# A change to a kernel

A Trainium2 kernel in raw Bass. Each change is traced through the code before it is run; then its result is given, and at the end why.

## The inputs

The reference program's inputs, by name, type and shape:

~~~text
x: float32 [8, 256, 256]
ctx_1024: float32 [8, 256, 256]
mask_1x1xSxS2_ik0: int32 [1, 1, 256, 256]
L0_xattn_Wq: float32 [256, 256]
L0_xattn_bq: float32 [256]
L0_xattn_Wk: float32 [256, 256]
L0_xattn_bk: float32 [256]
L0_xattn_Wv: float32 [256, 256]
L0_xattn_bv: float32 [256]
L0_xattn_Wo: float32 [256, 256]
L0_xattn_bo: float32 [256]
L0_ffn_gate_w: float32 [256, 8]
L0_ffn_w1: float32 [8, 256, 512]
L0_ffn_b1: float32 [8, 512]
L0_ffn_ln1_g: float32 [8, 512]
L0_ffn_ln1_b: float32 [8, 512]
L0_ffn_w2: float32 [8, 512, 256]
L0_ffn_b2: float32 [8, 256]
L0_ffn_ln_g: float32 [256]
L0_ffn_ln_b: float32 [256]
L1_xattn_Wq: float32 [256, 256]
L1_xattn_Wk: float32 [256, 256]
L1_xattn_Wv: float32 [256, 256]
L1_xattn_Wu: float32 [256, 256]
L1_xattn_bu: float32 [256]
L1_ffn_wg: float32 [32, 256]
L1_ffn_w1: float32 [32, 256, 256]
L1_ffn_w2: float32 [32, 256, 256]
L1_ffn_w3: float32 [32, 256, 256]
L1_ffn_sw1: float32 [256, 256]
L1_ffn_sw2: float32 [256, 256]
L1_ffn_sw3: float32 [256, 256]
~~~

## The kernel

This version passes the check below. Parts that the changes do not touch are left out, as marked.

~~~python
import numpy as np
import concourse.bass as bass
from concourse import mybir
from contextlib import ExitStack
fp32 = mybir.dt.float32
fp32r = mybir.dt.float32r
bf16 = mybir.dt.bfloat16
int32 = mybir.dt.int32
ALU = mybir.AluOpType
ACT = mybir.ActivationFunctionType
AX = mybir.AxisListType
P = 128
B, S, D = 8, 256, 256
N = B * S
NT = N // P
TB = S // P
KT = D // P
# ... lines 18 to 28 stand in the diff
TILES0 = N * K0 // P + E0 - 1 + 1
E1, K1, H1 = 32, 4, 256
# ... lines 31 to 33 left out
CAP = int(1.25 * N * K1 / E1)
SLOTS1 = E1 * CAP
SLOT_TILES = [(s, min(P, CAP - s)) for s in range(0, CAP, P)]
class Program:
# ... lines 38 to 45 left out
    def sem(self, name):
        if name not in self.sems:
            self.sems[name] = self.stack.enter_context(self.nc.semaphore(name))
        return self.sems[name]
    def pool_dma_sem(self, name):
        return self.lasting.enter_context(self.nc.semaphore(name))
    def renew_semaphores(self):
        sems = list(self.sems.values())
        def clear(engine, n):
            for sem in sems[n::5]:
                engine.sem_clear(sem)
# ... lines 57 to 74 left out
    def sb(self, name, shape, dtype):
        size = int(np.prod(shape[1:])) * (2 if dtype == bf16 else 4)
        at = self.top
        self.top = (at + size + 31) // 32 * 32
        assert self.top <= self.limit, (name, self.top)
# ... lines 80 to 87 stand in the diff
    c["x"] = p.sb("x_res", [P, NT, D], fp32)
# ... lines 89 to 97 stand in the diff
    c["mask_qk"] = p.sb("mask_qk", [P, TB, S], bf16)
    c["mask_kq"] = p.sb("mask_kq", [P, TB, S], bf16)
    c["minus_half"] = p.sb("minus_half", [P, NT], fp32)
    c["zero_row"] = p.sb("zero_row", [P, D], fp32)
# ... lines 102 to 114 stand in the diff
            nc.gpsimd.memset(c["ident"][:], 0.0).then_inc(ident_zero, 1)
            nc.gpsimd.memset(c["identb"][:], 0.0).then_inc(ident_zero, 1)
            nc.gpsimd.memset(c["zero_row"][:], 0.0).then_inc(made, 1)
            pool.wait_ge(ident_zero, 2)
            for n in ("ident", "identb"):
# ... lines 120 to 126 left out
class KeysAndValues:
    STORES = 3 * 16
    def __init__(self, p, c, l):
# ... lines 130 to 132 left out
        self.kk = [p.sb(f"k_parts{l}{u}", [P, 2, KT, S], fp32r) for u in (0, 1)]
        self.vv = [p.sb(f"v_ones{l}{u}", [P, TB, H, HV], fp32) for u in (0, 1)]
# ... lines 135 to 142 stand in the diff
        self.emptied = p.sem(f"kv_emptied{l}")
        self.stored = [p.sem(f"kv_stored{l}{u}") for u in (0, 1)]
# ... lines 145 to 147 left out
    def begin_act(self, act):
        for u in (0, 1):
            act.sem_inc(self.stored[u], self.STORES)
    def begin_dve(self, dve):
        for u in (0, 1):
            self.nc.vector.memset(self.vv[u][:, :, :, DH:DH + 1], 1.0).then_inc(self.ones, 1)
            self.nc.vector.memset(self.vv[u][:, :, :, DH + 1:HV], 0.0).then_inc(self.ones, 1)
# ... lines 155 to 157 left out
        sp.wait_ge(self.projected, b * 2 + 2)
        sp.dma_start(self.ctx[u][:], self.d["ctx"][bass.ds(b, 1)].rearrange("o p k t -> p (o k) t")).then_inc(self.ctx_loaded[u], 16)
# ... lines 160 to 169 stand in the diff
    def project(self, pe, b, u):
        nc, c, l, ctx = self.nc, self.c, self.l, self.ctx[u]
        pe.wait_ge(self.ctx_loaded[u], use_of(b, u) * 16 + 16)
# ... lines 173 to 179 left out
        for t in range(TB):
            for k in range(KT):
                last = nc.tensor.matmul(self.ps_v[u][:, t], ctx[:, k, t * P:(t + 1) * P], c[f"wv{l}"][:, k],
                                        start=k == 0, stop=k == KT - 1)
        last.then_inc(self.projected, 1)
    def high(self, act, b, u):
        nc, c = self.nc, self.c
        act.wait_ge(self.stored[u], (use_of(b, u) + 1) * self.STORES)
# ... lines 188 to 194 left out
    def low(self, dve, b, u):
        nc, c = self.nc, self.c
        dve.wait_ge(self.stored[u], (use_of(b, u) + 1) * self.STORES)
# ... lines 198 to 201 left out
                ins = nc.vector.scalar_tensor_tensor(self.kk[u][:, 1, m], self.ps_k[u][:, m], c["bk0"][:, m:m + 1],
                                                     high, ALU.add, ALU.subtract)
# ... lines 204 to 207 left out
        for t in range(TB):
            heads = self.ps_v[u][:, t].rearrange("p (h e) -> p h e", h=H)
            if self.l == 0:
                ins = nc.vector.tensor_tensor(self.vv[u][:, t, :, 0:DH], heads,
                                              c["bv0"][:].rearrange("p (h e) -> p h e", h=H), ALU.add)
            else:
                ins = nc.vector.tensor_copy(self.vv[u][:, t, :, 0:DH], heads)
        ins.then_inc(self.emptied, 1)
class Queries:
    def __init__(self, p, c, l):
        nc = self.nc = p.nc
        self.c, self.l, self.X = c, l, c["x"]
# ... lines 220 to 223 left out
        self.xnt = [p.sb(f"xnt{l}{u}", [P, KT, S], fp32) for u in (0, 1)]
        self.qq = [p.sb(f"q_parts{l}{u}", [P, 2, KT, S], fp32r) for u in (0, 1)]
# ... lines 226 to 232 stand in the diff
        self.q_done, self.q_high, self.q_low = p.sem(f"q_done{l}"), p.sem(f"q_high{l}"), p.sem(f"q_low{l}")
        self.stored = [p.sem(f"q_stored{l}{u}") for u in (0, 1)]
# ... lines 235 to 260 left out
                ins = nc.vector.scalar_tensor_tensor(self.qq[u][:, 1, m], self.ps_q[u][:, m], self.c["bq0"][:, m:m + 1],
                                                     high, ALU.add, ALU.subtract)
# ... lines 263 to 270 left out
    def begin_act(self, act):
        act.sem_inc(self.xt_copied, 2)
        for u in (0, 1):
            act.sem_inc(self.stored[u], 32)
# ... lines 275 to 290 left out
    def copy(self, act, b, u):
        act.wait_ge(self.xt_done, b + 3)
        act.wait_ge(self.q_done, b + 1)
        self.nc.scalar.activation(self.xnt[u][:], self.ps_t[u][:], ACT.Copy).then_inc(self.xt_copied, 1)
    def high(self, act, b, u):
        nc = self.nc
        act.wait_ge(self.q_done, b + 3)
        act.wait_ge(self.stored[u], use_of(b, u) * 32 + 32)
        for m in range(KT):
            if self.l == 0:
                ins = nc.scalar.activation(self.qq[u][:, 0, m], self.ps_q[u][:, m], ACT.Identity, bias=self.c["bq0"][:, m:m + 1])
            else:
                ins = nc.scalar.activation(self.qq[u][:, 0, m], self.ps_q[u][:, m], ACT.Copy)
        ins.then_inc(self.q_high, 1)
# ... lines 305 to 311 stand in the diff
            sp.wait_ge(self.stored[u], (B // 2 + 1) * 32)
def on(engine, step):
    return lambda b, u: step(engine, b, u)
def first_projections(p, c):
# ... lines 316 to 321 stand in the diff
    x_stats = p.sem("x_stats_done")
# ... lines 323 to 328 stand in the diff
        @block.gpsimd
        def _(pool):
            q.invert(pool, 1, range(NT))
        @block.tensor
# ... lines 333 to 353 stand in the diff
            kv.begin_dve(dve)
            q.begin_dve(dve)
            dve.wait_ge(c["x_loaded"], 16)
            for t in range(NT):
# ... lines 358 to 365 stand in the diff
            in_steps(dve, B, [(0, on(dve, q.norm)), (0, on(dve, kv.low)), (2, on(dve, q.low))])
# ... lines 367 to 386 stand in the diff
    O = p.sb(f"attn{l}", [P, TB, D], fp32)
# ... lines 388 to 400 stand in the diff
    scored = p.sem(f"scored{l}")
# ... lines 402 to 423 stand in the diff
    def exists(b, ahead):
        return not isinstance(b, int) or 0 <= b + ahead < B
    def each_batch(engine, f):
        f(0, 0)
        f(1, 1)
        with engine.Fori(0, B // 2 - 2) as i:
# ... lines 430 to 433 left out
    with nc.Block() as block:
        @block.gpsimd
        def _(pool):
            nc.gpsimd.memset(QS[0][32:64].bitcast(fp32), 0.0).then_inc(first_set, 1)
            nc.gpsimd.memset(QS[0][ROW_PAD:STACK].bitcast(fp32), 0.0).then_inc(first_set, 1)
            nc.gpsimd.memset(KS[0][ROW_PAD:STACK].bitcast(fp32), 1.0).then_inc(first_set, 1)
            nc.gpsimd.memset(QS[1][32:64].bitcast(fp32), 0.0).then_inc(stacks_set, 1)
            nc.gpsimd.memset(QS[1][ROW_PAD:STACK].bitcast(fp32), 0.0).then_inc(stacks_set, 1)
            nc.gpsimd.memset(KS[1][32:64].bitcast(fp32), 0.0).then_inc(stacks_set, 1)
            nc.gpsimd.memset(KS[1][ROW_PAD:STACK].bitcast(fp32), 1.0).then_inc(stacks_set, 1)
# ... lines 444 to 446 left out
            def batch(b, u):
# ... lines 448 to 453 left out
                if exists(b, -1):
# ... lines 455 to 457 left out
                if exists(b, -2) and l == 1:
# ... lines 459 to 465 left out
                pool.wait_ge(R.xn_kept, B + 2)
# ... lines 467 to 502 stand in the diff
            if fill:
                sp.wait_ge(c["filled"], B * c["FILLS"] * 16)
        @block.tensor
        def _(pe):
            pe.sem_inc(mixed, 2 * H)
            pe.sem_inc(vt_turned, 2)
            def score(b, u, n):
# ... lines 510 to 545 stand in the diff
                    pe.wait_ge(o_scaled, b + 1)
                    pe.wait_ge(x_added, b + 1)
                for qt in range(TB):
                    last = nc.tensor.transpose(ps_o[:, qt, g * P:(g + 1) * P], VT[:, g % 2, qt * P:(qt + 1) * P], c["ident"][:])
                last.then_inc(vt_turned, 1)
# ... lines 551 to 557 stand in the diff
                                                   c["ident"][:])
                last.then_inc(o_turned, 1)
            def project(b):
                pe.wait_ge(ot_copied, b + 1)
                for t in range(TB):
                    for k in range(KT):
                        last = nc.tensor.matmul(ps_y[:, t], OT[:, k, t * P:(t + 1) * P], c[f"wo{l}"][:, k],
# ... lines 565 to 595 stand in the diff
                            turn_mixed(b - 1, G - 1)
                        if h == TURN_O:
                            if exists(b, -2):
                                pe.wait_ge(R.exp_done, b * TB)
                            turn_o(b - 1)
                        if h == PROJECT:
                            project(b - 1)
# ... lines 603 to 609 stand in the diff
            pe.wait_ge(R.exp_done, B * TB)
            turn_o(B - 1)
            project(B - 1)
            R.count(pe, B - 2, ps_m)
            R.turn(pe, B - 1, 1, ps_m)
            R.logits(pe, B - 1, ps_m)
            pe.wait_ge(R.exp_done, (B + 1) * TB)
            R.count(pe, B - 1, ps_m)
        @block.vector
        def _(dve):
            dve.sem_inc(reduced, 2)
            dve.sem_inc(o_scaled, 1)
# ... lines 622 to 638 stand in the diff
                nc.vector.reciprocal(RINV[:], sums[:, :, :, DH]).then_inc(rinv_done, 1)
            def normalise(b, t):
                dve.wait_ge(rinv_done, b + 1)
                ins = nc.vector.tensor_tensor(O[:, t].rearrange("p (h e) -> p h e", h=H), sums[:, t, :, 0:DH],
                                              RINV[:, t].unsqueeze(2).broadcast_to([P, H, DH]), ALU.mult)
                if t == TB - 1:
                    ins.then_inc(o_scaled, 1)
            def add(b):
                dve.wait_ge(bias_added, b * TB + TB)
                dve.wait_ge(y_done, b + 1)
                at = X[:, bass.ds(b * TB, TB), :]
# ... lines 650 to 652 left out
                R.stats(dve, b, t)
# ... lines 654 to 668 stand in the diff
                                R.choose(dve, b - 2, parts.pop(0))
                    for part in parts:
                        R.choose(dve, b - 2, part)
                    if exists(b, -1):
                        if h == NORMALISE:
                            invert(b - 1)
                        if h > NORMALISE and h - NORMALISE <= TB:
                            normalise(b - 1, h - NORMALISE - 1)
                        if h == ADD:
                            add(b - 1)
                        if h > ADD and h - ADD <= TB:
                            stats(b - 1, h - ADD - 1)
                        if h == R_NORM - 1:
# ... lines 682 to 707 left out
        def _(act):
            act.sem_inc(probs_done, 2)
            act.sem_inc(vt_copied, 1)
            R.begin_act(act)
            def copy_mixed(b, g):
                act.wait_ge(mixed, b * H + (g + 1) * HQ + 2 * H)
                act.wait_ge(vt_turned, b * G + g + 1)
                nc.scalar.activation(VT[:, g % 2], ps_v[:, 0:S], ACT.Copy).then_inc(vt_copied, 1)
            def copy_o(b):
                act.wait_ge(o_turned, b + 1)
                nc.scalar.activation(OT[:].rearrange("p k t -> p (k t)"), ps_m[:], ACT.Copy).then_inc(ot_copied, 1)
            def batch(b, u):
                for h in range(H):
# ... lines 721 to 728 stand in the diff
                    if exists(b, -2):
                        if h == R_COPY:
                            R.copy_turned(act, b - 2, ps_m)
                        if h == R_EXP:
                            R.exp(act, b - 2, ps_m)
                    if h == COPY_O and exists(b, -1):
                        copy_o(b - 1)
            each_batch(act, batch)
            copy_mixed(B - 1, G - 1)
            R.copy_turned(act, B - 2, ps_m)
            R.exp(act, B - 2, ps_m)
            copy_o(B - 1)
            R.copy_turned(act, B - 1, ps_m)
            R.exp(act, B - 1, ps_m)
    psum.close()
def in_steps(engine, n, stages, unroll=2):
    most = max(lag for lag, _ in stages)
    first = (most + unroll - 1) // unroll
    last = n // unroll
# ... lines 748 to 762 left out
    c["before"] = p.sb("before", [P, P], bf16)
# ... lines 764 to 789 left out
class Routing:
    def __init__(self, p, c, l, E, K):
        nc = p.nc
        self.nc, self.c, self.l, self.E, self.K = nc, c, l, E, K
        self.X = c["x"]
# ... lines 795 to 849 left out
        self.places_read = p.sem(f"m{l}_places_read")
        self.slots_done = p.sem(f"m{l}_slots_done")
        self.STEPS = 13 if l == 0 else 26
    def begin_dve(self, dve):
        dve.sem_inc(self.xn_done, 1)
        dve.sem_inc(self.step, self.STEPS)
        self.nc.vector.memset(self.carry[:], 0.0).then_inc(self.places_read, 1)
# ... lines 857 to 898 left out
    def turn(self, pe, r, u, bank):
        pe.wait_ge(self.xn_done, r + 2)
        pe.wait_ge(self.places_read, r + 1)
# ... lines 902 to 906 left out
    def copy_turned(self, act, r, bank):
# ... lines 908 to 911 left out
        self.nc.scalar.activation(self.xnt[:].rearrange("p k t -> p (k t)"), bank[:], ACT.Copy).then_inc(self.xt_copied, 1)
# ... lines 913 to 922 left out
    def top(self, dve, r, bank):
        dve.wait_ge(self.logits_done, r + 2)
        dve.wait_ge(self.exp_done, r * TB + TB)
        self.nc.vector.tensor_reduce(self.ntop[:], bank[:, 0:TB * self.E].rearrange("p (t e) -> p t e", t=TB), AX.X, ALU.max,
                                     negate=True).then_inc(self.top_done, 1)
# ... lines 928 to 933 left out
    def chain(self, dve, r):
# ... lines 935 to 937 left out
        def ready():
            dve.wait_ge(self.step, (r + 1) * self.STEPS + self.done)
        return then, ready
    def choose(self, dve, r, part):
# ... lines 942 to 1008 left out
        if part == 8:
            ready()
            with nc.allow_low_precision(reason="the sums are 0 or 1"):
                nc.vector.tensor_reduce(self.M[:].rearrange("p t e -> p (t e)"), self.hot[:].rearrange("p k t e -> p (t e) k"),
                                        AX.X, ALU.add).then_inc(self.chosen, 1)
# ... lines 1014 to 1027 left out
        nc.tensor.matmul(bank[:, 0:TB * E], self.c["before"][:], self.M[:].rearrange("p t e -> p (t e)"), start=True, stop=False)
# ... lines 1029 to 1034 left out
    def place(self, dve, r, u, bank):
# ... lines 1036 to 1038 left out
        dve.wait_ge(self.places_read, r + 1)
# ... lines 1040 to 1043 left out
        nc.vector.tensor_tensor(self.carry[:], self.carry[:], bank[:, TB * E:(TB + 1) * E], ALU.add)\
            .then_inc(self.places_read, 1)
# ... lines 1046 to 1082 left out
def place_first(p, c):
    nc = p.nc
    E, K = E0, K0
    SLOT = c["slot"] = p.sb("slot0", [P, K, NT], int32)
# ... lines 1087 to 1108 left out
    with nc.Block() as block:
# ... lines 1110 to 1124 left out
        def _(pe):
# ... lines 1126 to 1128 left out
            nc.tensor.transpose(ps_ln[:], ln_rows[:], c["ident"][0:2 * E0 * HT0, 0:2 * E0 * HT0]).then_inc(ln_turned, 1)
# ... lines 1130 to 1136 left out
        def _(dve):
            done = [0]
            def then(ins):
                ins.then_inc(step, 1)
                done[0] += 1
                dve.wait_ge(step, done[0])
# ... lines 1143 to 1172 left out
def experts_first(p, c):
# ... lines 1174 to 1189 left out
    psum = ExitStack()
# ... lines 1191 to 1200 left out
    with nc.Block() as block:
# ... lines 1202 to 1210 left out
        def _(pe):
# ... lines 1212 to 1215 left out
            def turn_x(j, u):
                pe.wait_ge(x_loaded[u], use_of(j, u, NB) * 16 + 16)
                pe.wait_ge(x_copied, j + 1)
                for k in range(KT):
                    last = nc.tensor.transpose(ps_x[u % 2][:, k * P:(k + 1) * P], xg[u][:, k * P:(k + 1) * P], c["ident"][:])
# ... lines 1221 to 1233 left out
                    last = nc.tensor.transpose(ps_t[u % 2][:, k * P:(k + 1) * P], hs[u][:, k * P:(k + 1) * P], c["ident"][:])
# ... lines 1235 to 1245 left out
        def _(act):
            act.sem_inc(x_copied, 2)
            act.sem_inc(h_gelu, 2)
            def copy_x(j, u):
                act.wait_ge(x_turned, j + 1 + NB)
                act.wait_ge(h_made, j + 1)
                nc.scalar.activation(xt[u % 2][:].rearrange("p k t -> p (k t)"), ps_x[u % 2][:, 0:D], ACT.Copy).then_inc(x_copied, 1)
# ... lines 1253 to 1267 left out
        def _(dve):
# ... lines 1269 to 1287 left out
            def bias_y(j, u):
                e = dve.value_load(TE[0:1, bass.ds(j, 1)], min_val=0, max_val=E0 - 1)
                dve.wait_ge(y_made, j + 3)
                dve.wait_ge(y_stored[u], use_of(j, u, NB) * 16 + 16)
# ... lines 1292 to 1301 left out
def use_of(j, u, buffers=2):
    return (j - u) // buffers
def combine_first(p, c):
    nc = p.nc
    X, XN, W, SLOT = c["x"], c["xn"], c["weight"], c["slot"]
# ... lines 1307 to 1320 left out
    loaded = p.sem("ln_loaded")
# ... lines 1322 to 1324 left out
    normed, scaled, added = p.sem("f_normed"), p.sem("f_scaled"), p.sem("f_added")
    done, done_stats = p.sem("x_mixture_added"), p.sem("x_new_stats")
    with nc.Block() as block:
        @block.sync
        def _(sp):
            for buf, n in zip(gb, ("ln_g", "ln_b")):
                sp.dma_start(buf[:], across_partitions(p.dram["m0_" + n], D)).then_inc(loaded, 16)
# ... lines 1332 to 1362 left out
        def _(dve):
            dve.wait_ge(loaded, 32)
# ... lines 1365 to 1381 left out
            def norm(t):
                dve.wait_ge(rstd_done, t + 1)
                nc.vector.tensor_scalar(f[t % NF][:], f[t % NF][:], mv[:, t % NF, 0:1], rs[:, t % NF:t % NF + 1],
                                        ALU.subtract, ALU.mult).then_inc(normed, 1)
            def scale(t):
                dve.wait_ge(normed, t + 1)
                nc.vector.tensor_tensor(f[t % NF][:], f[t % NF][:], gb[0][:], ALU.mult).then_inc(scaled, 1)
            def add(t):
                dve.wait_ge(scaled, t + 1)
                nc.vector.tensor_tensor(f[t % NF][:], f[t % NF][:], X[:, t], ALU.add).then_inc(added, 1)
            def shift(t):
                dve.wait_ge(added, t + 1)
                nc.vector.tensor_tensor(X[:, t], f[t % NF][:], gb[1][:], ALU.add).then_inc(done, 1)
            def new_stats(t):
                dve.wait_ge(done, t + 1)
                nc.vector.bn_stats(c["stats"][:, t], X[:, t]).then_inc(done_stats, 1)
# ... lines 1398 to 1418 left out
class Gated:
    def __init__(self, p):
# ... lines 1421 to 1428 left out
        self.psum = ExitStack()
        self.ps_a, self.ps_b, self.ps_y = (self.psum.enter_context(nc.psum_tensor(f"ps_m1{n}", [P, 2, 512], fp32)) for n in "aby")
        self.shared_loaded, self.shared_high, self.shared_low = (p.sem("shared_w_" + n) for n in ("loaded", "high", "low"))
# ... lines 1432 to 1469 left out
    def high_x(self, act, item, u, x, n):
        act.wait_ge(self.up_made, (item + 1) * HT1)
        self.nc.scalar.activation(self.xp[0][u][:, :, 0:n], x, ACT.Copy).then_inc(self.x_high, 1)
# ... lines 1473 to 1477 left out
    def high_gated(self, act, item, u, n):
        act.wait_ge(self.down_made, item - 1 + self.NB)
        act.wait_ge(self.gated, (item + 3) * HT1)
        self.nc.scalar.activation(self.gp[0][u][:, :, 0:n], self.gt[u][:, :, 0:n], ACT.Copy).then_inc(self.g_high, 1)
# ... lines 1482 to 1491 left out
    def low_gated(self, dve, item, u, n):
        dve.wait_ge(self.g_high, item + 1)
        self.nc.vector.tensor_tensor(self.gp[1][u][:, :, 0:n], self.gt[u][:, :, 0:n], self.gp[0][u][:, :, 0:n].bitcast(fp32),
                                     ALU.subtract).then_inc(self.g_low, 1)
def experts_second(p, c, R, F):
# ... lines 1497 to 1508 left out
    psum = ExitStack()
# ... lines 1510 to 1515 left out
    with nc.Block() as block:
# ... lines 1517 to 1537 left out
        def _(pool):
            R.scatter(pool, B - 1, (B - 1) % 2)
            pool.sem_inc(w_low, 2 * NB)
            def split(e, u):
# ... lines 1542 to 1545 left out
                nc.gpsimd.tensor_tensor(dnw[1][u][:], w[u][:, 2], dnw[0][u][:].bitcast(fp32), ALU.subtract).then_inc(w_low, 1)
# ... lines 1547 to 1551 left out
        def _(pe):
            F.begin_pe(pe)
            pe.sem_inc(x_turned, NB)
            def turn(e, u):
                pe.wait_ge(x_loaded[u], use_of(e, u, NB) * 32 + 32)
# ... lines 1557 to 1570 left out
        def _(act):
# ... lines 1572 to 1574 left out
            def high_weights(e, u):
                act.wait_ge(w_loaded[u], use_of(e, u, NB) * 48 + 48)
                act.wait_ge(F.up_made, (e + 1) * HT1)
                nc.scalar.activation(upw[0][u % 2][:], w[u][:, 0:2], ACT.Copy).then_inc(w_high, 1)
                act.wait_ge(F.down_made, e + 1)
                nc.scalar.activation(dnw[0][u][:], w[u][:, 2], ACT.Copy).then_inc(w_high, 1)
# ... lines 1581 to 1591 left out
            nc.scalar.activation(F.shared_parts[0][:], F.shared[:], ACT.Copy).then_inc(F.shared_high, 1)
        @block.vector
        def _(dve):
            F.begin_dve(dve)
            def copy_y(e, u):
                dve.wait_ge(F.down_made, e + 1 + NB)
                dve.wait_ge(y_stored[u], use_of(e, u, NB) * 32 + 32)
# ... lines 1599 to 1604 left out
def combine_second(p, c, F):
    nc = p.nc
    X, XNT, W, SLOT = c["x"], c["xnt"], c["weight"], c["slot_read"]
# ... lines 1608 to 1612 left out
    added, done = p.sem("z_added"), p.sem("out_stored")
    out = p.dram["out"].rearrange("(t p) d -> t p d", p=P)
    with nc.Block() as block:
        @block.sync
        def _(sp):
            for t in range(NT):
                sp.wait_ge(added, K1 * (t + 1))
                sp.dma_start(out[t], X[:, t]).then_inc(done, 16)
            sp.wait_ge(done, 16 * NT)
# ... lines 1622 to 1664 left out
def prepare_mixtures(p, c):
# ... lines 1666 to 1673 left out
    def fill(sp, b):
        for l in (0, 1):
            rows = c[f"slots_in{l}"].rearrange("(b p n) d -> b p n d", b=B, p=P)
            sp.dma_start(rows[bass.ds(b, 1)].rearrange("o p n d -> p (o n) d"),
                         c["zero_row"][:].unsqueeze(1).broadcast_to([P, rows.shape[2], D])).then_inc(c["filled"], 16)
# ... lines 1679 to 1741 left out
~~~

## The check

Each version is built for the chip and then run in the instruction-level simulator with its race detector on. The run must end, and the outputs must be finite and agree with the reference within bounds. A version can fail by a data race, a semaphore race, a deadlock, NaN or inf, wrong values, a read of memory that it has not written, or a refusal by the build. The simulator fills memory that was never written with NaN and refuses most reads of bytes that still belong to an earlier tile.

## Change 1, to the kernel above

~~~diff
--- before.py
+++ after.py
@@ -18,11 +18,13 @@
 H, DH = 16, 16
 HV = 32
 HQ = P // HV
+HM = H // KT
 NEG = -float(2 ** 100)
 EPS = 1e-5
 ROW_PAD = 64
 ROW_MAX = ROW_PAD + 1
 STACK = ROW_MAX + 2
+KV_LOADS = (1 + HM + 1) * 16
 E0, K0, H0 = 8, 2, 512
 HT0 = H0 // P
 CHOOSE = 10
@@ -80,8 +82,15 @@
         return self.nc.alloc_sbuf_tensor_at(name, shape, dtype, offset=at)
     def scratch(self, name, shape, dtype):
         return self.nc.dram_tensor(name, shape, dtype, kind="Internal").ap()
+def by_element(w):
+    return w[:].rearrange("p k (m h e) -> p (k m) e h", m=KT, e=DH)
+def by_head(w):
+    return w[:].rearrange("p k (m e h) -> p (k m) e h", m=KT, e=DH)
 def across_partitions(ap, n):
     return bass.AP(ap.tensor, ap.offset, [[0, P], [1, n]])
+def load_by_element(engine, dst, src, done):
+    for h in range(HM):
+        engine.dma_start(dst[h::HM], src[h * DH:(h + 1) * DH]).then_inc(done, 16)
 def load_constants(p):
     nc, d = p.nc, p.dram
     c = {}
@@ -89,9 +98,10 @@
     for l in (0, 1):
         for w in ("q", "k", "v", "o"):
             c[f"w{w}{l}"] = p.sb(f"w{w}{l}", [P, KT, D], fp32)
+    c["wk0_in"] = p.sb("wk0_in", [P, KT, D], fp32)
     for n in ("bq0", "bk0"):
         c[n] = p.sb(n, [P, KT], fp32)
-    for n in ("bv0", "bo0", "bo1"):
+    for n in ("bo0", "bo1"):
         c[n] = p.sb(n, [P, D], fp32)
     c["ident"] = p.sb("ident", [P, P], fp32)
     c["identb"] = p.sb("identb", [P, P], bf16)
@@ -102,13 +112,13 @@
     c["stats"] = p.sb("x_stats", [P, NT, 6], fp32)
     c["kv_loaded"], c["x_loaded"], made = p.sem("kv_weights_loaded"), p.sem("x_loaded"), p.sem("constants_made")
     ident_zero = p.sem("identity_zeroed")
+    c["wk0_loaded"] = p.sem("wk0_loaded")
     with nc.Block() as block:
         @block.sync
         def _(sp):
-            for w in ("k", "v"):
-                sp.dma_start(c[f"w{w}0"][:], d[f"w{w}0"]).then_inc(c["kv_loaded"], 16)
-            sp.dma_start(c["bk0"][:], d["bk0"]).then_inc(c["kv_loaded"], 16)
-            sp.dma_start(c["bv0"][:], across_partitions(d["bv0"], D)).then_inc(c["kv_loaded"], 16)
+            sp.dma_start(c["wk0_in"][:], d["wk0"]).then_inc(c["wk0_loaded"], 16)
+            sp.dma_start(c["wv0"][:], d["wv0"]).then_inc(c["kv_loaded"], 16)
+            load_by_element(sp, c["bk0"], d["bk0"], c["kv_loaded"])
             sp.dma_start(c["x"][:], d["x"].rearrange("(t p) d -> p t d", p=P)).then_inc(c["x_loaded"], 16)
         @block.gpsimd
         def _(pool):
@@ -135,8 +145,8 @@
         self.psum = ExitStack()
         self.ps_k = [self.psum.enter_context(nc.psum_tensor(f"ps_k{l}{u}", [P, KT, S], fp32)) for u in (0, 1)]
         self.ps_v = [self.psum.enter_context(nc.psum_tensor(f"ps_v{l}{u}", [P, TB, D], fp32)) for u in (0, 1)]
-        self.kd = c[f"kd{l}"] = p.scratch(f"kd{l}", [2, D, N], fp32)
-        self.vd = c[f"vd{l}"] = p.scratch(f"vd{l}", [N, H * HV], fp32)
+        self.kd = c[f"kd{l}"] = p.scratch(f"kd{l}", [2, B, KT, P, S], fp32)
+        self.vd = c[f"vd{l}"] = p.scratch(f"vd{l}", [B, P, TB * H * HV], fp32)
         self.ctx_loaded = [p.sem(f"ctx_loaded{l}{u}") for u in (0, 1)]
         self.projected = p.sem(f"kv_projected{l}")
         self.high_done = p.sem(f"k_high{l}")
@@ -160,10 +170,10 @@
     def store(self, sp, b, u):
         sp.wait_ge(self.emptied, b * 2 + 2 + 4)
         for part in (0, 1):
-            sp.dma_start(self.kd[part, :, bass.ds(b * S, S)].rearrange("(m p) t -> p m t", p=P),
+            sp.dma_start(self.kd[part, bass.ds(b, 1)].rearrange("o m p t -> p (o m) t"),
                          self.kk[u][:, part].bitcast(fp32)).then_inc(self.stored[u], 16)
-        sp.dma_start(self.vd[bass.ds(b * S, S), :].rearrange("(t p) e -> p t e", p=P),
-                     self.vv[u][:].rearrange("p t h e -> p t (h e)")).then_inc(self.stored[u], 16)
+        sp.dma_start(self.vd[bass.ds(b, 1)].rearrange("o p e -> p (o e)"),
+                     self.vv[u][:].rearrange("p t h e -> p (t h e)")).then_inc(self.stored[u], 16)
     def end(self, sp):
         for u in (0, 1):
             sp.wait_ge(self.stored[u], (B // 2 + 1) * self.STORES)
@@ -226,7 +236,7 @@
         self.psum = ExitStack()
         self.ps_t = [self.psum.enter_context(nc.psum_tensor(f"ps_xt{l}{u}", [P, KT, S], fp32)) for u in (0, 1)]
         self.ps_q = [self.psum.enter_context(nc.psum_tensor(f"ps_q{l}{u}", [P, KT, S], fp32)) for u in (0, 1)]
-        self.qd = c[f"qd{l}"] = p.scratch(f"qd{l}", [2, D, N], fp32)
+        self.qd = c[f"qd{l}"] = p.scratch(f"qd{l}", [2, B, KT, P, S], fp32)
         self.aggregated, self.tiles = p.sem(f"x_aggregated{l}"), 0
         self.var_done, self.rstd_done = p.sem(f"var_done{l}"), p.sem(f"rstd_done{l}")
         self.xn_done, self.xt_done, self.xt_copied = p.sem(f"xn_done{l}"), p.sem(f"xt_done{l}"), p.sem(f"xt_copied{l}")
@@ -305,7 +315,7 @@
     def store(self, sp, b, u):
         sp.wait_ge(self.q_low, b + 3)
         for part in (0, 1):
-            sp.dma_start(self.qd[part, :, bass.ds(b * S, S)].rearrange("(m p) t -> p m t", p=P),
+            sp.dma_start(self.qd[part, bass.ds(b, 1)].rearrange("o m p t -> p (o m) t"),
                          self.qq[u][:, part].bitcast(fp32)).then_inc(self.stored[u], 16)
     def end(self, sp):
         for u in (0, 1):
@@ -316,6 +326,9 @@
     nc, d = p.nc, p.dram
     start = p.top
     raw = p.sb("mask_raw", [P, 2, TB, S], int32)
+    c["bv0"] = p.sb("bv0", [P, D], fp32)
+    raw_w = {w: p.sb(f"{w}_in", [P, KT, D], fp32) for w in ("wq0", "wk1", "wq1")}
+    ordered = p.sem("wk0_ordered")
     q_loaded, rest_loaded, scaled = p.sem("q_weights_loaded"), p.sem("constants_loaded"), p.sem("constants_scaled")
     kv, q = KeysAndValues(p, c, 0), Queries(p, c, 0)
     p.top = start
@@ -323,6 +336,7 @@
     with nc.Block() as block:
         @block.sync
         def _(sp):
+            sp.dma_start(c["bv0"][:], across_partitions(d["bv0"], D)).then_inc(c["kv_loaded"], 16)
             in_steps(sp, B, [(0, on(sp, kv.load)), (2, on(sp, kv.store)), (3, on(sp, q.store))])
             kv.end(sp)
             q.end(sp)
@@ -333,21 +347,24 @@
         def _(pe):
             kv.begin_pe(pe)
             q.begin_pe(pe)
-            pe.wait_ge(c["kv_loaded"], 64)
+            pe.wait_ge(c["kv_loaded"], KV_LOADS)
+            pe.wait_ge(ordered, 1)
             in_steps(pe, B, [(0, on(pe, kv.project)), (0, on(pe, q.transposes)), (1, on(pe, q.project))])
         @block.scalar
         def _(act):
             kv.begin_act(act)
             q.begin_act(act)
-            act.dma_start(c["wq0"][:], d["wq0"]).then_inc(q_loaded, 16)
-            act.dma_start(c["bq0"][:], d["bq0"]).then_inc(q_loaded, 16)
+            act.dma_start(raw_w["wq0"][:], d["wq0"]).then_inc(q_loaded, 16)
+            load_by_element(act, c["bq0"], d["bq0"], q_loaded)
             act.dma_start(raw[:, 0], d["mask_qk"]).then_inc(rest_loaded, 16)
             act.dma_start(raw[:, 1], d["mask_kq"]).then_inc(rest_loaded, 16)
             for w in ("wo0", "wk1", "wv1", "wq1", "wo1"):
-                act.dma_start(c[w][:], d[w]).then_inc(rest_loaded, 16)
+                act.dma_start((raw_w[w] if w in raw_w else c[w])[:], d[w]).then_inc(rest_loaded, 16)
             for n in ("bo0", "bo1"):
                 act.dma_start(c[n][:], across_partitions(d[n], D)).then_inc(rest_loaded, 16)
-            act.wait_ge(c["kv_loaded"], 64)
+            act.wait_ge(c["wk0_loaded"], 16)
+            nc.scalar.activation(by_head(c["wk0"]), by_element(c["wk0_in"]), ACT.Copy).then_inc(ordered, 1)
+            act.wait_ge(c["kv_loaded"], KV_LOADS)
             in_steps(act, B, [(0, on(act, kv.high)), (0, on(act, q.copy)), (1, on(act, q.high))])
         @block.vector
         def _(dve):
@@ -358,8 +375,8 @@
                 nc.vector.bn_stats(c["stats"][:, t], c["x"][:, t]).then_inc(x_stats, 1)
             dve.wait_ge(x_stats, NT)
             q.aggregate(dve, range(NT))
-            dve.wait_ge(q_loaded, 32)
-            nc.vector.tensor_scalar(c["wq0"][:], c["wq0"][:], DH ** -0.5, None, ALU.mult).then_inc(scaled, 1)
+            dve.wait_ge(q_loaded, 16 + HM * 16)
+            nc.vector.tensor_scalar(by_head(c["wq0"]), by_element(raw_w["wq0"]), DH ** -0.5, None, ALU.mult).then_inc(scaled, 1)
             nc.vector.tensor_scalar(c["bq0"][:], c["bq0"][:], DH ** -0.5, None, ALU.mult).then_inc(scaled, 1)
             dve.wait_ge(scaled, 2)
             dve.wait_ge(q.rstd_done, 1)
@@ -367,20 +384,23 @@
             dve.wait_ge(rest_loaded, 16 * 9)
             for n, m in enumerate(("mask_qk", "mask_kq")):
                 nc.vector.tensor_scalar(c[m][:], raw[:, n], 0, NEG, ALU.is_equal, ALU.mult).then_inc(scaled, 1)
-            nc.vector.tensor_scalar(c["wq1"][:], c["wq1"][:], D ** -0.5, None, ALU.mult).then_inc(scaled, 1)
-            dve.wait_ge(scaled, 5)
+            nc.vector.tensor_scalar(by_head(c["wq1"]), by_element(raw_w["wq1"]), D ** -0.5, None, ALU.mult).then_inc(scaled, 1)
+            nc.vector.tensor_copy(by_head(c["wk1"]), by_element(raw_w["wk1"])).then_inc(scaled, 1)
+            dve.wait_ge(scaled, 6)
     q.psum.close()
     kv.psum.close()
 def attention(p, c, l, R, fill):
     nc = p.nc
     masked = l == 0
+    HH = H // 2
+    assert HH == HM
     start = p.top
     KS = [p.sb(f"k_stack{l}{u}", [STACK, H, S], fp32r) for u in (0, 1)]
     QS = [p.sb(f"q_stack{l}{u}", [STACK, H, S], fp32r) for u in (0, 1)]
     V = [p.sb(f"v{l}{u}", [P, TB, H, HV], fp32) for u in (0, 1)]
     NMAX = [p.sb(f"neg_max{l}{u}", [P, TB, H], fp32) for u in (0, 1)]
-    MT = p.sb(f"neg_max_t{l}", [H, 2, S], fp32r)
-    NP = 4
+    MT = p.sb(f"neg_max_t{l}", [HH, 2, 2, S], fp32r)
+    NP = 2 * HQ
     PT = p.sb(f"probs{l}", [P, NP, TB, S], fp32)
     VT = p.sb(f"mixed_t{l}", [P, 2, S], fp32)
     RINV = p.sb(f"rinv{l}", [P, TB, H], fp32)
@@ -388,13 +408,13 @@
     OT = p.sb(f"attn_t{l}", [P, KT, S], fp32)
     p.top = start
     psum = ExitStack()
-    ps_s = [psum.enter_context(nc.psum_tensor(f"ps_s{l}{u}", [P, 2, S], fp32)) for u in (0, 1)]
+    ps_s = [psum.enter_context(nc.psum_tensor(f"ps_s{l}{u}", [P, TB, S], fp32)) for u in (0, 1)]
     ps_p = [psum.enter_context(nc.psum_tensor(f"ps_p{l}{u}", [P, TB, S], fp32)) for u in (0, 1)]
     ps_v = psum.enter_context(nc.psum_tensor(f"ps_vt{l}", [P, 512], fp32))
     ps_o = psum.enter_context(nc.psum_tensor(f"ps_o{l}", [P, TB, 512], fp32))
     ps_m = psum.enter_context(nc.psum_tensor(f"ps_m{l}", [P, 512], fp32))
     ps_y = ps_o[:, 0].rearrange("p (t d) -> p t d", t=TB)
-    md = p.scratch(f"md{l}", [B, 2, H, S], fp32)
+    md = p.scratch(f"md{l}", [B, 2, 2, HH, S], fp32)
     X = c["x"]
     first_set, stacks_set = p.sem(f"first_stacks_set{l}"), p.sem(f"stacks_set{l}")
     loaded = [[p.sem(f"kqv_loaded{l}{u}{part}") for part in (0, 1)] for u in (0, 1)]
@@ -402,22 +422,23 @@
     reduced = p.sem(f"max_reduced{l}")
     max_turned = p.sem(f"max_turned{l}")
     max_split = p.sem(f"max_split{l}")
-    max_stored, max_loaded = p.sem(f"max_stored{l}"), p.sem(f"max_loaded{l}")
+    max_stored = p.sem(f"max_stored{l}")
+    max_loaded = [p.sem(f"max_loaded{l}{part}") for part in (0, 1)]
     shifted = p.sem(f"scores_shifted{l}")
     probs_done = p.sem(f"probs_done{l}")
     mixed = p.sem(f"values_mixed{l}")
     o_scaled, o_turned, ot_copied = p.sem(f"o_scaled{l}"), p.sem(f"o_turned{l}"), p.sem(f"ot_copied{l}")
     vt_copied, vt_turned = p.sem(f"vt_copied{l}"), p.sem(f"vt_turned{l}")
     y_done, x_added, bias_added = p.sem(f"y_done{l}"), p.sem(f"x_added{l}"), p.sem(f"bias_added{l}")
-    LOADS = 7 * 16
-    HH = H // 2
+    v_loaded = [p.sem(f"v_loaded{l}{u}") for u in (0, 1)]
+    LOADS = 6 * 16
     G = H // HQ
-    UNITS = (1, 1, 2, 1, 2, 1, 2, 2, 2, 2, 0, 0, 0, 0, 0, 0)
-    assert sum(UNITS) == H and sum(UNITS[:6]) == HH
-    TURN_MAXIMA = 10
+    UNITS = (2, 1, 1, 1, 1, 1, 1, 1, 1, 1, 1, 1, 1, 1, 1, 0)
+    TURN_MAXIMA = {8: 0, 15: 1}
+    assert sum(UNITS) == H and sum(UNITS[:8]) >= HH
     TURN_MIXED = {10: 0, 12: 1, 14: 2}
-    TURN_LAST, NORMALISE, TURN_O, COPY_O, PROJECT, ADD = 1, 2, 5, 6, 7, 8
-    R_TURN, R_COPY, R_LOGITS, R_EXP, R_NORM, R_COUNT, R_PLACE = 0, 1, 2, 4, 12, 14, 14
+    MIX_LAST, TURN_LAST, NORMALISE, TURN_O, COPY_O, PROJECT, ADD = 1, 2, 3, 6, 7, 8, 9
+    R_TURN, R_COPY, R_LOGITS, R_EXP, R_NORM, R_COUNT, R_PLACE = 0, 1, 2, 4, 12, 13, 13
     R_CHOOSE = {6: (0,), 7: (1, 2), 8: (3, 4), 9: (5, 6), 10: (7, 8), 11: (9,)}
     def units(h):
         return range(sum(UNITS[:h]), sum(UNITS[:h + 1]))
@@ -467,36 +488,46 @@
         @block.sync
         def _(sp):
             def load(b, u, part):
-                sp.wait_ge(mixed, b * H + (part + 1) * HH)
+                if exists(b, -2):
+                    sp.wait_ge(shifted, (b - 2) * H + (part + 1) * HH)
                 heads = slice(part * HH, (part + 1) * HH)
                 for name, buf, parts in (("kd", KS[u], (0, 1, 0)), ("qd", QS[u], (0, 0, 1))):
                     for row, hl in enumerate(parts):
-                        src = c[f"{name}{l}"][hl, :, bass.ds(b * S, S)].rearrange("(h e) t -> e h t", h=H)
-                        sp.dma_start(buf[row * DH:(row + 1) * DH, heads].bitcast(fp32), src[:, heads])\
+                        src = c[f"{name}{l}"][hl, bass.ds(b, 1), part].rearrange("o (e h) t -> (o e) (h t)", h=HH)
+                        sp.dma_start(buf[row * DH:(row + 1) * DH, heads].rearrange("e h t -> e (h t)").bitcast(fp32), src)\
                             .then_inc(loaded[u][part], 16)
-                sp.dma_start(V[u][:, :, heads],
-                             c[f"vd{l}"][bass.ds(b * S, S), :].rearrange("(t p) (h e) -> p t h e", p=P, h=H)[:, :, heads])\
-                    .then_inc(loaded[u][part], 16)
-            def maxima(b, u):
-                sp.wait_ge(max_split, b * 2 + 2)
-                sp.dma_start(md[bass.ds(b, 1)].rearrange("o a h t -> h (o a) t"), MT[:].bitcast(fp32)).then_inc(max_stored, 16)
-                sp.wait_ge(max_stored, b * 16 + 16)
-                sp.dma_start(QS[u][ROW_MAX:STACK].rearrange("a h t -> a (h t)").bitcast(fp32),
-                             md[bass.ds(b, 1)].rearrange("o a h t -> (o a) (h t)")).then_inc(max_loaded, 16)
+            def load_v(b, u):
+                sp.wait_ge(mixed, b * H + H)
+                sp.dma_start(V[u][:].rearrange("p t h e -> p (t h e)"),
+                             c[f"vd{l}"][bass.ds(b, 1)].rearrange("o p e -> p (o e)")).then_inc(v_loaded[u], 16)
+            def maxima(b, u, part):
+                sp.wait_ge(max_split, b * 4 + part * 2 + 2)
+                sp.dma_start(md[bass.ds(b, 1), part].rearrange("o a h t -> h (o a) t"), MT[:, part].bitcast(fp32))\
+                    .then_inc(max_stored, 16)
+                sp.wait_ge(max_stored, b * 32 + part * 16 + 16)
+                sp.dma_start(QS[u][ROW_MAX:STACK, part * HH:(part + 1) * HH].rearrange("a h t -> a (h t)").bitcast(fp32),
+                             md[bass.ds(b, 1), part].rearrange("o a h t -> (o a) (h t)")).then_inc(max_loaded[part], 16)
             sp.dma_start(R.gate[:], p.dram[f"m{l}_gate_w"]).then_inc(R.gate_loaded, 16)
             sp.wait_ge(first_set, 4)
             load(0, 0, 0)
             load(0, 0, 1)
+            load_v(0, 0)
             sp.wait_ge(stacks_set, 4)
             load(1, 1, 0)
-            maxima(0, 0)
+            maxima(0, 0, 0)
+            maxima(0, 0, 1)
             def batch(b, u):
                 if exists(b, 1):
                     load(b + 1, 1 - u, 1)
+                    if exists(b, -1):
+                        maxima(b, u, 1)
+                    load_v(b + 1, 1 - u)
+                elif exists(b, -1):
+                    maxima(b, u, 1)
                 if exists(b, 2):
                     load(b + 2, u, 0)
                 if exists(b, 1):
-                    maxima(b + 1, 1 - u)
+                    maxima(b + 1, 1 - u, 0)
                 if fill:
                     fill(sp, b)
             each_batch(sp, batch)
@@ -510,36 +541,41 @@
                 if n % HH == 0:
                     pe.wait_ge(loaded[u][n // HH], (use_of(b, u) + 1) * LOADS)
                 pe.wait_ge(reduced, b * H + n + 1)
-                bank, qt = ps_s[n % 2], n % 2
-                for j in (0, 1):
-                    h = 2 * (n // 2) + j
-                    last = nc.tensor.matmul(bank[:, j], QS[u][0:ROW_PAD + 1, h, qt * P:(qt + 1) * P], KS[u][0:ROW_PAD + 1, h],
-                                            start=True, stop=not masked)
-                    if masked:
-                        last = nc.tensor.matmul(bank[:, j], c["identb"][:], c["mask_qk"][:, qt], start=False, stop=True)
+                bank = ps_s[n % 2]
+                if masked:
+                    nc.tensor.matmul(bank[:].rearrange("p t k -> p (t k)"), c["identb"][:],
+                                     c["mask_qk"][:].rearrange("p t k -> p (t k)"), start=True, stop=False)
+                for qt in range(TB):
+                    last = nc.tensor.matmul(bank[:, qt], QS[u][0:ROW_PAD + 1, n, qt * P:(qt + 1) * P], KS[u][0:ROW_PAD + 1, n],
+                                            start=not masked, stop=not masked or qt == TB - 1)
                 last.then_inc(scored, 1)
-            def turn_maxima(b, u):
-                pe.wait_ge(reduced, b * H + H + 2)
+            def turn_maxima(b, u, part):
+                pe.wait_ge(reduced, b * H + (part + 1) * HH + 2)
                 for qt in range(TB):
-                    last = nc.tensor.transpose(ps_m[0:H, qt * P:(qt + 1) * P], NMAX[u][:, qt], c["ident"][:])
+                    last = nc.tensor.transpose(ps_m[0:HH, qt * P:(qt + 1) * P], NMAX[u][:, qt, part * HH:(part + 1) * HH],
+                                               c["ident"][:])
                 last.then_inc(max_turned, 1)
             def shift(b, u, h):
                 pe.wait_ge(probs_done, b * H + h + 1)
+                bank = ps_p[h % 2]
+                if masked:
+                    nc.tensor.matmul(bank[:].rearrange("p t k -> p (t k)"), c["identb"][:],
+                                     c["mask_kq"][:].rearrange("p t k -> p (t k)"), start=True, stop=False)
                 for kt in range(TB):
-                    last = nc.tensor.matmul(ps_p[h % 2][:, kt], KS[u][:, h, kt * P:(kt + 1) * P], QS[u][:, h],
-                                            start=True, stop=not masked)
-                    if masked:
-                        last = nc.tensor.matmul(ps_p[h % 2][:, kt], c["identb"][:], c["mask_kq"][:, kt],
-                                                start=False, stop=True)
+                    last = nc.tensor.matmul(bank[:, kt], KS[u][:, h, kt * P:(kt + 1) * P], QS[u][:, h],
+                                            start=not masked, stop=not masked or kt == TB - 1)
                 last.then_inc(shifted, 1)
-            def mix(b, u, h):
-                pe.wait_ge(probs_done, b * H + h + 3)
-                if h % HQ == 0:
-                    pe.wait_ge(vt_copied, b * G + h // HQ + 1)
-                rows = ps_v[h % HQ * HV:(h % HQ + 1) * HV, 0:S]
+            def mix(b, u, g):
+                pe.wait_ge(probs_done, b * H + (g + 1) * HQ + 2)
+                pe.wait_ge(vt_copied, b * G + g + 1)
+                if g == 0:
+                    pe.wait_ge(v_loaded[u], (use_of(b, u) + 1) * 16)
                 for kt in range(TB):
-                    last = nc.tensor.matmul(rows, V[u][:, kt, h], PT[:, h % NP, kt], start=kt == 0, stop=kt == TB - 1)
-                last.then_inc(mixed, 1)
+                    for j in range(HQ):
+                        h = g * HQ + j
+                        last = nc.tensor.matmul(ps_v[j * HV:(j + 1) * HV, 0:S], V[u][:, kt, h], PT[:, h % NP, kt],
+                                                start=kt == 0, stop=kt == TB - 1)
+                last.then_inc(mixed, HQ)
             def turn_mixed(b, g):
                 pe.wait_ge(vt_copied, b * G + g + 2)
                 if g == 0:
@@ -551,7 +587,7 @@
             def turn_o(b):
                 pe.wait_ge(o_scaled, b + 2)
                 if isinstance(b, int) and b == 0:
-                    pe.wait_ge(max_split, b * 2 + 4)
+                    pe.wait_ge(max_split, b * 4 + 6)
                 for k in range(KT):
                     for t in range(TB):
                         last = nc.tensor.transpose(ps_m[:, k * S + t * P:k * S + (t + 1) * P], O[:, t, k * P:(k + 1) * P],
@@ -565,31 +601,40 @@
                                                 start=k == 0, stop=k == KT - 1)
                 last.then_inc(y_done, 1)
             R.begin_pe(pe)
-            for n in range(H):
+            for n in range(HH):
                 score(0, 0, n)
-            turn_maxima(0, 0)
+            turn_maxima(0, 0, 0)
+            for n in range(HH, H):
+                score(0, 0, n)
+            pe.wait_ge(max_split, 2)
+            turn_maxima(0, 0, 1)
             pe.wait_ge(stacks_set, 4)
             def batch(b, u):
-                pe.wait_ge(max_loaded, b * 16 + 16)
                 for h in range(H):
+                    if h % HH == 0:
+                        pe.wait_ge(max_loaded[h // HH], b * 16 + 16)
                     shift(b, u, h)
                     if exists(b, 1):
                         for n in units(h):
                             score(b + 1, 1 - u, n)
-                    if h >= 1:
-                        mix(b, u, h - 1)
-                    elif exists(b, -1):
-                        mix(b - 1, 1 - u, H - 1)
-                    if exists(b, 1) and h == TURN_MAXIMA:
-                        turn_maxima(b + 1, 1 - u)
+                    if h % HQ == MIX_LAST:
+                        if h > MIX_LAST:
+                            mix(b, u, h // HQ - 1)
+                        elif exists(b, -1):
+                            mix(b - 1, 1 - u, G - 1)
+                    if exists(b, 1) and h in TURN_MAXIMA:
+                        if TURN_MAXIMA[h] == 1 and exists(b, -2):
+                            pe.wait_ge(R.places_read, b)
+                        turn_maxima(b + 1, 1 - u, TURN_MAXIMA[h])
                     if exists(b, -2):
                         if h == R_TURN:
+                            pe.wait_ge(max_split, b * 4 + 4)
                             R.turn(pe, b - 2, u, ps_m)
                         if h == R_LOGITS:
                             R.logits(pe, b - 2, ps_m)
                         if h == R_COUNT:
                             if exists(b, 1):
-                                pe.wait_ge(max_split, b * 2 + 4)
+                                pe.wait_ge(max_split, b * 4 + 6)
                             R.count(pe, b - 2, ps_m)
                     if exists(b, -1):
                         if h == TURN_LAST:
@@ -603,7 +648,7 @@
                     if h in TURN_MIXED:
                         turn_mixed(b, TURN_MIXED[h])
             each_batch(pe, batch)
-            mix(B - 1, (B - 1) % 2, H - 1)
+            mix(B - 1, (B - 1) % 2, G - 1)
             turn_mixed(B - 1, G - 1)
             R.turn(pe, B - 2, 0, ps_m)
             R.logits(pe, B - 2, ps_m)
@@ -622,17 +667,15 @@
             dve.sem_inc(x_added, 1)
             def reduce(b, u, n):
                 dve.wait_ge(scored, b * H + n + 1)
-                hp = 2 * (n // 2)
-                nc.vector.tensor_reduce(NMAX[u][:, n % 2, hp:hp + 2], ps_s[n % 2][:], AX.X, ALU.max,
-                                        negate=True).then_inc(reduced, 1)
-            def split_maxima(b):
-                dve.wait_ge(max_turned, b + 1)
+                nc.vector.tensor_reduce(NMAX[u][:, :, n], ps_s[n % 2][:], AX.X, ALU.max, negate=True).then_inc(reduced, 1)
+            def split_maxima(b, part):
+                dve.wait_ge(max_turned, b * 2 + part + 1)
                 if exists(b, -1):
-                    dve.wait_ge(max_stored, b * 16)
-                rows = ps_m[0:H, 0:S]
-                nc.vector.tensor_copy(MT[:, 0], rows).then_inc(max_split, 1)
-                dve.wait_ge(max_split, b * 2 + 1)
-                nc.vector.tensor_tensor(MT[:, 1], rows, MT[:, 0].bitcast(fp32), ALU.subtract).then_inc(max_split, 1)
+                    dve.wait_ge(max_stored, b * 32 + part * 16 - 16)
+                rows = ps_m[0:HH, 0:S]
+                nc.vector.tensor_copy(MT[:, part, 0], rows).then_inc(max_split, 1)
+                dve.wait_ge(max_split, b * 4 + part * 2 + 1)
+                nc.vector.tensor_tensor(MT[:, part, 1], rows, MT[:, part, 0].bitcast(fp32), ALU.subtract).then_inc(max_split, 1)
             sums = ps_o[:].rearrange("p t (h e) -> p t h e", h=H)
             def invert(b):
                 dve.wait_ge(vt_turned, (b + 1) * G + 2)
@@ -654,15 +697,18 @@
             rinv_done = p.sem(f"rinv_done{l}")
             R.begin_dve(dve)
             nc.vector.memset(KS[0][32:64].bitcast(fp32), 0.0).then_inc(first_set, 1)
-            for n in range(H):
+            for n in range(HH):
                 reduce(0, 0, n)
-            split_maxima(0)
+            split_maxima(0, 0)
+            for n in range(HH, H):
+                reduce(0, 0, n)
+            split_maxima(0, 1)
             def batch(b, u):
                 for h in range(H):
                     parts = list(R_CHOOSE.get(h, ())) if exists(b, -2) else []
                     if exists(b, 1):
-                        if h == TURN_MAXIMA:
-                            split_maxima(b + 1)
+                        if h in TURN_MAXIMA:
+                            split_maxima(b + 1, TURN_MAXIMA[h])
                         for n in units(h):
                             reduce(b + 1, 1 - u, n)
                             if parts:
@@ -721,8 +767,8 @@
                     act.wait_ge(shifted, b * H + h + 1)
                     act.wait_ge(mixed, b * H + h + 1 + 2 * H - NP)
                     nc.scalar.activation(PT[:, h % NP], ps_p[h % 2][:], ACT.Exp).then_inc(probs_done, 1)
-                    if h % HQ == 0:
-                        if h > 0:
+                    if h % HQ == MIX_LAST:
+                        if h > MIX_LAST:
                             copy_mixed(b, h // HQ - 1)
                         elif exists(b, -1):
                             copy_mixed(b - 1, G - 1)
~~~

### Trace

1. Hunks in order.
- Constants: `HM = 8`, `KV_LOADS = 160`.
- Helpers `by_element`, `by_head`, `load_by_element`.
- `wk0_in` added (2048 B); `bv0` moved out of the constants.
- `wk0_loaded` added; `bk0` comes in eight DMAs.
- Scratch `kd`, `vd`, `qd` reshaped, with their stores.
- First projections: `bv0`, `raw_w`, `ordered`, reordered `wk0`, `wq0`, `wk1`, `wq1`; `scaled` reaches 6.
- Attention: `MT` split by part, `NP` 4 to 8, `ps_s` unit becomes one head, `md` reshaped, `max_loaded` per part, `v_loaded`, `LOADS` 96, new `UNITS`, `TURN_MAXIMA`, and stage numbers.
- Sync: `load`, `load_v`, `maxima(b, u, part)`.
- PE: one wide mask matmul, `turn_maxima` by part, `mix` by group, new waits.
- DVE: `reduce` and `split_maxima` by head and part.
- ACT: `copy_mixed` at `h % HQ == MIX_LAST`.

2. Permutation. Input column m*128 + h*16 + e goes to m*128 + e*8 + h. Bias: `dst[h::HM]` takes partitions h, h+8, ..., 16 of them, from rows h*16 to h*16+15, so partition e*8+h gets h*16+e. Consistent. The stored row p = e*8+h is read back by `"o (e h) t -> (o e) (h t)"`, h=8, with m = `part`, so half `part` holds heads 8*part onwards. Values close. The strided partitions are a DMA operand; the compute operands keep dim 0 whole.

3. Load counts. `kv_loaded`: wv0, eight bk0, bv0 = 10*16 = 160. `q_loaded`: 16 + 128 = 144, matching `16 + HM * 16`. `rest_loaded`: 2 + 5 + 2 = 9. `wk0`: ACT waits for `wk0_loaded`, writes, increments `ordered`; PE waits for `ordered`. `scaled`: 2 + 2 + 1 + 1 = 6. All close.

4. Space. `PT` grows by 8192 B, `MT` by 2048 B, constants by 1024 B. `Routing` and the limit are left out, so no total can be formed. The attention tiles come to about 100 KiB; nothing printed points to an overflow.

5. Mask matmul. `bank[:]` is 2*256*4 = 2048 B, one bank, 512 columns. It is issued with `start=True`; the two halves then accumulate with `start=False`. Unmasked, each half has `start=True`; the second clears bits but not the finished first half's data, as the Trainium skill says under PSUM. Legal.

6. `score` with `reduced` (starts at 2): item n waits for b*16+n+1, so item n-2 is reduced. `NMAX[u][:, :, n]` is [P, 2], as is the reduction of [P, 2, 256] along X. Closes.

7. K/Q reload: `shifted` has no offset; batch 2 part 0 waits for 8, the first eight heads of batch 0. V: `mixed` starts at 32 and `load_v(2)` waits for 48, all of batch 0 mixed. `PT`: head 8 of batch 0 waits for 16*0+8+1+32-8 = 33; `mix(0,0)` raises 32 to 36, freeing slot 0. PE reaches that mix at h=5. No cycle. `vt_copied` (starts at 1) and `vt_turned` (starts at 2) also match: `mix(b,g)` waits for b*4+g+1, and `copy_mixed(b,2)` at h=13 needs the turn at h=10.

8. `ps_m` before `turn_o(0)` in batch 1. The wait is `max_split >= 6`, yet batch 1 is fully split only at 8. Is the part 1 read uncovered? At batch 1, h=1, `score(2, 1, 2)` waits for `reduced >= 35`, which is the reduction of batch 2 item 0. That is issued on DVE after `split_maxima(1, 1)`. VectorE is strict FIFO in the Trainium skill's account of the queues, and the kernel increments once after several instructions in `low`. The short wait is repaired by `score`.

9. `ps_m` at h=8. The stages are now `TURN_O` 6, `COPY_O` 7, `PROJECT` 8, with `TURN_MAXIMA = {8: 0, 15: 1}`. Take b=1. At h=6 PE runs `turn_o(0)`, filling all 512 columns of `ps_m`. At h=7 ACT runs `nc.scalar.activation(OT..., ps_m[:], ACT.Copy).then_inc(ot_copied, 1)` after exp of head 7. At h=8 PE runs, in this order, `shift`, `score`, `turn_maxima(2, 0, 0)`, and only then `project(0)`, which holds `pe.wait_ge(ot_copied, b + 1)`. `turn_maxima` writes `ps_m[0:8, 0:256]`. Does anything earlier order it after the ACT copy?

10. PE's waits before that write:
- `shift(1, 1, 8)`: `probs_done >= 16+9 = 25`. It starts at 2, so 23 exps: 16 of batch 0 and heads 0 to 6 of batch 1. The copy follows exp of head 7, so this falls short.
- `max_loaded[1] >= 32`: from `maxima(1, 1, 1)`, which depends on `max_split` and `max_stored` for maxima split at h=15 of batch 0. No copy.
- `score(2, 0, 9)`: `reduced >= 32+10`, item 7, reduced on DVE at h=6.
- `turn_maxima`: `reduced >= 32+8+2 = 42`, the same item.
- Item 8 at h=7: `loaded[0][1]`, whose DMA waits for `shifted >= 16`. No copy.
- The last wait on ACT through `vt_copied` is at h=5 or earlier.

11. Could DVE's item 7 carry the order? DVE up to h=6 does reductions, `invert`, `normalise` and, from batch 2, `R.top` and `choose` parts. The printed waits there are on `scored`, `rinv_done`, `vt_turned` and routing semaphores. `add`, which waits for `y_done`, stands at h=9. Part of `choose` is left out, but in batch 1 `exists(b, -2)` is false and no `choose` runs. Nothing leads to `ot_copied`.

12. Before the change `PROJECT` was 7 and `TURN_MAXIMA` was 10, so the `ot_copied` wait preceded the write. Now it follows it. ACT may be reading `ps_m` while PE writes the same bank and quadrant. That is also the collision pair in the Trainium skill's PSUM page. In time the two are near: after exp 6, ACT runs exp 7 and then the copy, while PE runs shift 8, score 9 and the transposes.

13. Other places on `ps_m`. Part 1 at h=15 waits for `places_read >= b` when routing exists, and for reductions issued after split part 0. `R.turn` at h=0 has `max_split >= b*4+4`, complete. `R.count` at h=13 has b*4+6, right for part 0 of the next batch. These close.

14. Weighing: layout, load counts, slot reuse and progress close. The unordered write of `ps_m` by `turn_maxima(b+1, 1-u, 0)` against the read in `copy_o(b-1)` stands from batch 1 on, with no printed wait joining them. It is met in the first attention layer, before any value could be compared. The forecast is a data race on `ps_m`.

Verdict before the run: it fails with a data race (chance of passing: 10 in 100).

### Result

The version failed with a data race.

~~~text
PsumBankConflict: PSUM bank conflict (core 0): Activation READ(ps_m0) and the earlier PE WRITE(ps_m0) both use PSUM bank 7, partitions 0-31, and nothing orders them: the earlier instruction is PE instruction #391 and engine Activation is only synchronized with PE instructions through #380.
Prior Instruction I-1631 :  PE Matmult out=[dt.float32@ps_m0_set+128:[[512, 8], [1, 128]]] in=[dt.float32@ident_63_set:[[128, 128], [1, 128]], dt.float32@neg_max00_811_set+16:[[32, 128], [1, 8]]] start_tensor_calc=True stop_tensor_calc=True is_transpose=True tile_size=(128, 32) tile_position=(0, 0)  update:S[max_turned0]++1
Current Instruction I-3796 : ACT Activation wait:S[o_turned0]>=1 out=[dt.float32@attn_t0_818_set:[[512, 128], [1, 512]]] in=[dt.float32@ps_m0_set:[[512, 128], [1, 512]], 0, 1, 0] func=ActivationFunctionType.Copy  update:S[ot_copied0]++1
~~~

## Trying a fix

Steps 9 and 10 found this: I-1631, PE #391, is the second transpose of `turn_maxima(2, 0, 0)`; I-3796 is `copy_o(0)`, synchronised only through #380, the end of `shift(1, 1, 7)`. PE needs `ot_copied >= b` before that turn, without moving any stage.

~~~diff
--- before.py
+++ after.py
@@ -624,4 +624,6 @@
                             mix(b - 1, 1 - u, G - 1)
                     if exists(b, 1) and h in TURN_MAXIMA:
+                        if TURN_MAXIMA[h] == 0 and exists(b, -1):
+                            pe.wait_ge(ot_copied, b)
                         if TURN_MAXIMA[h] == 1 and exists(b, -2):
                             pe.wait_ge(R.places_read, b)
~~~

`copy_o(b - 1)` raises `ot_copied` to b, so the write at h=8 now follows the read. The copy needs only `turn_o` from h=6, and `project(b - 1)` waits for the same count later in h=8, so no cycle arises. Batch 0 has no such copy and skips the wait. No space changes. The part 1 turn and `R.count` hold on the printed waits; a fault hidden behind this one, in routing or layer 1, is the remaining risk. Chance of passing: 85 in 100.

The patched version passed the check.

The run confirms that one wait orders `turn_maxima` after `copy_o` and that no second fault hid behind it; the version was not run on a chip. It is a cure and gives up only the unsafe overlap, since `project(b - 1)` waits for the same count in that step. "The copy needs only `turn_o` from h=6" is false: in ACT's order it also follows the exp of head 7, which waits on `shifted` and `mixed`.

## Why change 1 failed

The deciding rule is the one that step 12 takes from the PSUM page: two engines on one bank and quadrant need ordering, whatever bytes they touch. If the two accesses overlap on a chip, `PSUM_COLLISION` is raised. A write landing before the read also puts maxima in place of attention output.

Before the change `project(b - 1)` at h=7 held the `ot_copied` wait ahead of the turn at h=10.

The trace in hindsight. The forecast was right, by the real cause. Steps 9 and 10 decided it: the block order at h=8, and `probs_done` >= 25 giving only 23 exps.

Step 8 is wrong in one detail: "`score(2, 1, 2)`" should be `score(2, 0, 2)`, since batch 1 calls `score(b + 1, 1 - u, n)` with u=1. Its `reduced >= 35` recounts correctly: 35 less 2 is 33, item 0 of batch 2.

Step 4 could not form a space total because lines are left out. The patched version passed, which settles that doubt, and also the load counts, the `PT` reuse and the short `max_split` wait of steps 3, 7 and 8 for the simulator.

To carry over. When stage numbers move in a software-pipelined kernel that shares one PSUM bank, list every writer and reader of the bank per step in issue order. Check that each access is ordered after the earlier accesses of the other engines to the same quadrants, by a wait that stands before it in that step or in an earlier one, directly or through a chain of waits.
